# A change to a kernel

A Trainium2 kernel in Tile for eight cores. Each change is traced through the code before it is run; then its result is given, and at the end why.

## The inputs

From the reference program:

~~~python
kernel_name = 'mk_decoder_postln_d1_seqx_r4_97d4a1'
~~~

The reference program's inputs, by name, type and shape, before any split over the cores:

~~~text
x: bfloat16 [32, 128, 1024]
ctx_4096: bfloat16 [32, 128, 1024]
L0_attn_wq: bfloat16 [1024, 1024]
L0_attn_wk: bfloat16 [256, 1024]
L0_attn_wv: bfloat16 [256, 1024]
L0_attn_wo: bfloat16 [1024, 1024]
L0_xattn_weight: bfloat16 [128, 128, 3]
L0_ffn_A: bfloat16 [8, 16, 1024]
L0_ffn_B: bfloat16 [8, 1024, 16]
L0_ffn_Wr: bfloat16 [8, 1024]
L0_ffn_br: bfloat16 [8]
~~~

## The kernel

This version passes the check below.

~~~python
import math
import ml_dtypes
import numpy as np
from concourse import bass, mybir
from concourse.libnrt import PhysicalAddress, logical_to_physical_core_id
from concourse.kernels.custom_comms.operand import get_peer_info
B8 = ("core_a", "core_b", "hbm")
BF = mybir.dt.bfloat16
F32 = mybir.dt.float32
I32 = mybir.dt.int32
ACT = mybir.ActivationFunctionType
ALU = mybir.AluOpType
AX = mybir.AxisListType
ENG = mybir.EngineType
NB = 4
D = 1024
LN_EPS = 1e-5
COS_EPS = 1e-8
SCALE = 1.0 / math.sqrt(32.0)
HUGE = 3e38
SAFE = 1e18
G_BUFS = 9
HALVES = ((0, 0, 512), (1, 0, 512))
QUARTERS = ((0, 0, 256), (0, 256, 256), (1, 0, 256), (1, 256, 256))
def input_shard_spec():
    return {"x": (B8, None, None), "ctx_4096": (B8, None, None)}
def phys_of(logical):
    return PhysicalAddress.from_phys(logical_to_physical_core_id(logical))
def host_tables():
    ident = np.eye(128, dtype=np.float32)
    rot = np.zeros((128, 128), np.float32)
    for h in range(4):
        for d in range(16):
            rot[h * 32 + d, h * 32 + d + 16] = -1.0
            rot[h * 32 + d + 16, h * 32 + d] = 1.0
    up = np.arange(128)[None, :] >= np.arange(128)[:, None]
    mask_qk = np.where(up.T, HUGE, -HUGE).astype(np.float32)
    onehot = np.zeros((128, 64), np.float32)
    onehot[:, 31] = 1.0
    ones = np.ones((128, 128), np.float32)
    bf = np.concatenate([ident, rot.T, rot, mask_qk, ones, onehot], axis=1)
    inv = 1.0 / 10000.0 ** (np.arange(0, 32, 2, dtype=np.float32) / 32)
    fr = np.arange(128, dtype=np.float32)[:, None] * inv[None, :]
    emb = np.concatenate([fr, fr], axis=-1).T
    cs = np.concatenate([np.tile(np.cos(emb), (4, 1)), np.tile(np.sin(emb), (4, 1))], axis=1)
    return np.ascontiguousarray(bf.astype(ml_dtypes.bfloat16)), np.ascontiguousarray(cs.astype(np.float32))
def kernel(tc, ins, outs):
    nc = tc.nc
    x, ctx = ins["x"], ins["ctx_4096"]
    wq, wk, wv, wo = (ins["L0_attn_w" + s] for s in "qkvo")
    xw = ins["L0_xattn_weight"]
    fA, fB, fW, fb = (ins["L0_ffn_" + s] for s in ("A", "B", "Wr", "br"))
    out = outs[0]
    nc.scalar.preload_act_table_set("natural_log_exp_and_others")
    bf_np, cs_np = host_tables()
    bf_dram = nc.inline_tensor(bf_np, name="tab_bf")
    cs_dram = nc.inline_tensor(cs_np, name="tab_cs")
    with (
        tc.sbuf_pool(name="keep", bufs=1) as keep,
        tc.sbuf_pool(name="work", bufs=1) as work,
        tc.sbuf_pool(name="tiny", bufs=6) as tiny,
        tc.tile_pool(name="dram", bufs=1, space=bass.MemoryType.DRAM) as dram,
        tc.psum_pool(name="ps", bufs=1) as ps,
    ):
        replay = []
        def small(name):
            return ps.tile([128, 512], F32, tag="ol" if replay else "y", bufs=2 if replay else 4, name=name)
        def smallb(name):
            return ps.tile([128, 8, 128], BF, tag="y", bufs=4, name=name)
        def side(name, dtype=F32):
            return ps.tile([128, 512] if dtype == F32 else [128, 8, 128], dtype, tag="ol", bufs=2, name=name)
        def bank(name):
            return ps.tile([128, 512], F32, tag="sc", bufs=2, name=name)
        gath = [None, None, keep.tile([128, 7, D], BF, name="gath2")[:]]
        tails = [keep.tile([128, 7, D // 2], BF, name=f"tail{h}")[:] for h in range(2)]
        wr16 = dram.tile([16, D], BF, name="wr16")
        rnd = dram.tile([NB * D + 1], F32, name="rnd")
        simd = dram.tile([2, NB * D + 4], BF, name="simd")
        x_sb = keep.tile([128, NB, D], BF, name="x_sb")
        early = [keep.tile([128, 8 * D], BF, tag=f"early{k}", name=f"early{k}") for k in range(2)]
        wqT = early[0][:].rearrange("p (i c g m) -> p i c g m", i=8, c=2, g=4)
        xT = early[1][:, 0:4096].rearrange("p (i t) -> p i t", i=8)
        wkT = early[1][:, 4096:6144].rearrange("p (i t) -> p i t", i=8)
        wvT = early[1][:, 6144:8192].rearrange("p (i t) -> p i t", i=8)
        woT = keep.tile([128, 2, 4, D], BF, name="woT")
        kT = keep.tile([128, 2, 2, 512], BF, name="kT")
        V = keep.tile([128, NB, 256], BF, name="V")
        t1 = keep.tile([128, 2, 4, 512], BF, name="t1")
        t2 = keep.tile([128, 2, 4, 512], BF, name="t2")
        attnT = keep.tile([128, 2, 4, 512], BF, name="attnT")
        S = keep.tile([128, 3, NB, D], BF, name="S")
        AT = keep.tile([128, 8, 144], BF, name="AT")
        Bt = keep.tile([128, 128, 8], BF, name="Bt")
        Wc = keep.tile([128, 3, 128], BF, name="Wc")
        brow = keep.tile([1, 8], BF, name="brow")
        tb = keep.tile([128, 704], BF, name="tb")
        cs = keep.tile([128, 256], F32, name="cs")
        minus_half = keep.tile([128, 1], F32, name="minus_half")
        acc = keep.tile([128, NB, 12], F32, name="acc")
        flag = keep.tile([1, 1], I32, name="flag")
        x1 = [keep.tile([128, D], BF, name=f"x1_{b}") for b in range(NB)]
        x2 = [keep.tile([128, D], BF, name=f"x2_{b}") for b in range(NB)]
        ot = x1
        loT = [keep.tile([128, 128], BF, name=f"loT_{b}") for b in range(NB)]
        ident, rotT, rot, mask_qk, ones = (tb[:, i * 128:(i + 1) * 128] for i in range(5))
        onehot = tb[:, 640:704]
        cosb = cs[:, 0:128].unsqueeze(1).to_broadcast([128, 4, 128])
        sinb = cs[:, 128:256].unsqueeze(1).to_broadcast([128, 4, 128])
        def v4(ap):
            return ap.rearrange("p (b s) -> p b s", b=4)
        def bsl(b):
            return slice(b * 128, (b + 1) * 128)
        junk = keep.tile([128, 512], BF, name="junk")
        nc.vector.memset(junk[:], 0.0)
        nc.vector.memset(minus_half[:], -0.5)
        ln_eps = keep.tile([128, 1], F32, name="ln_eps")
        nc.vector.memset(ln_eps[:], LN_EPS)
        nc.sync.dma_start(out=tb[:, 0:128], in_=bf_dram[:, 0:128])
        for b in range(NB):
            nc.sync.dma_start(out=x_sb[:, b, :], in_=x[b, :, :])
        p = ps.tile([128, 512], F32, tag="ol", bufs=2, name="warm")
        for _ in range(9):
            nc.tensor.matmul(p[:], junk[:, 0:128], junk[:], start=True, stop=True)
        for c in range(2):
            nc.sync.dma_start_transpose(wkT[:, :, bsl(c)], wk[bsl(c), :])
        wq_parts = []
        def load_wq(c):
            for r in range(4):
                t = work.tile([128, D], BF, tag="g", bufs=G_BUFS, name="wqn")
                nc.sync.dma_start_transpose(t[:].rearrange("p (i o) -> p i o", i=8), wq[bsl(c * 4 + r), :])
                wq_parts.append(t)
        nc.sync.dma_start(out=cs[:], in_=cs_dram[:, :])
        nc.sync.dma_start(out=tb[:, 128:704], in_=bf_dram[:, 128:704])
        load_wq(0)
        for c in range(2):
            nc.sync.dma_start_transpose(wvT[:, :, bsl(c)], wv[bsl(c), :])
        e = [S[:, 0, b, :] for b in range(NB)]
        for b in range(NB):
            nc.sync.dma_start(out=e[b], in_=ctx[b, :, :])
        load_wq(1)
        for t in range(8):
            nc.sync.dma_start_transpose(woT[:, :, :, bsl(t)].rearrange("p c r o -> p (c r) o"), wo[bsl(t), :])
        xwn = work.tile([128, 128, 3], BF, name="xwn")
        nc.sync.dma_start(out=xwn[:], in_=xw[:, :, :])
        nc.sync.dma_start(out=brow[:], in_=fb[:].unsqueeze(0))
        for i in range(2):
            nc.sync.dma_start(out=wr16[i * 8:(i + 1) * 8, :], in_=fW[:, :])
        bn = work.tile([128, 8, 8, 16], BF, name="bn")
        nc.sync.dma_start(out=bn[:].rearrange("p h o r -> p h (o r)"),
                          in_=fB[:, :, :].rearrange("h (p o) r -> p h (o r)", o=8))
        nc.sync.dma_start_transpose(AT[:, :, 0:128], fA[:, :, :].rearrange("h r d -> (h r) d"))
        nc.sync.dma_start_transpose(AT[:, :, 128:144], wr16[:, :])
        for b in range(NB):
            p = smallb("xp")
            for i in range(8):
                nc.tensor.transpose(p[:, i, :], x_sb[:, b, bsl(i)], ident)
            (nc.scalar.copy if b % 2 else nc.vector.tensor_copy)(xT[:, :, bsl(b)], p[:])
        kps = []
        for c in range(2):
            p = small("kp")
            for i in range(8):
                nc.tensor.matmul(p[:], wkT[:, i, bsl(c)], xT[:, i, :], start=(i == 0), stop=(i == 7))
            kc = work.tile([128, 512], BF, tag="kc", bufs=2, name="kc")
            ks = work.tile([128, 512], BF, tag="ks", bufs=2, name="ks")
            nc.vector.tensor_mul(v4(kc[:]), v4(p[:]), cosb)
            nc.vector.tensor_mul(v4(ks[:]), v4(p[:]), sinb)
            kps.append((kc, ks))
        for c in range(2):
            kc, ks = kps[c]
            p1, p2 = small("k1"), small("k2")
            nc.tensor.matmul(p1[:], ident, kc[:], start=True, stop=False)
            nc.tensor.matmul(p1[:], rotT, ks[:], start=False, stop=True)
            nc.scalar.copy(kT[:, 0, c, :], p1[:])
            nc.tensor.matmul(p2[:], rot, kc[:], start=True, stop=False)
            nc.tensor.matmul(p2[:], ident, ks[:], start=False, stop=True)
            nc.scalar.copy(kT[:, 1, c, :], p2[:])
        def v_proj(b):
            p = small("vp")
            for i in range(8):
                nc.tensor.matmul(p[:, 0:256], xT[:, i, bsl(b)], wvT[:, i, :], start=(i == 0), stop=(i == 7))
            nc.scalar.copy(V[:, b, :], p[:, 0:256])
        def keep_warm(n):
            p = ps.tile([128, 512], F32, tag="ol", bufs=2, name="warm")
            for _ in range(n):
                nc.tensor.matmul(p[:], junk[:, 0:128], junk[:], start=True, stop=True)
        def q_proj(c, g):
            p = small("qp")
            for i in range(8):
                nc.tensor.matmul(p[:], wqT[:, i, c, g, :], xT[:, i, :], start=(i == 0), stop=(i == 7))
            nc.vector.tensor_mul(v4(t1[:, c, g, :]), v4(p[:]), cosb)
            nc.vector.tensor_mul(v4(t2[:, c, g, :]), v4(p[:]), sinb)
        def q_perm(c):
            for r in range(4):
                nc.vector.tensor_copy(wqT[:, :, c, :, r * 32:(r + 1) * 32],
                                      wq_parts[c * 4 + r][:].rearrange("p (i g d) -> p i g d", i=8, g=4))
        prods = []
        def products(b):
            e2, ed = S[:, 1, b, :], S[:, 2, b, :]
            prods.append((e2, ed))
            nc.scalar.activation(e2, e[b], ACT.Square)
            nc.vector.memset(ed[:, 0:1], 0.0)
            nc.vector.tensor_mul(ed[:, 1:D], e[b][:, 1:D], e[b][:, 0:D - 1])
        q_perm(0)
        for b in range(NB):
            products(b)
        for g in range(4):
            q_proj(0, g)
        probs = {}
        def att_scores(c, b, h):
            P = work.tile([128, 2, 4, 128], BF, tag="P", bufs=3, name="P")
            for j in range(2):
                r = h * 2 + j
                rs = slice(r * 32, (r + 1) * 32)
                sc = bank("sc")
                for v, t in ((0, t1), (1, t2)):
                    nc.tensor.matmul(v4(sc[:]), kT[rs, v, c, bsl(b)], t[rs, c, :, bsl(b)], start=(v == 0), stop=(v == 1))
                i = c * 4 + r
                nc.scalar.activation(P[:, j].rearrange("p g q -> p (g q)"), sc[:], ACT.Exp, scale=SCALE,
                                     accum_out=acc[:, b, i:i + 1])
                nc.gpsimd.affine_select(out=P[:, j], in_=P[:, j], pattern=[[0, 4], [1, 128]], compare_op=ALU.is_ge,
                                        fill=0.0, base=0, channel_multiplier=-1)
            probs[c, b, h] = P
        def att_values(c, b, h):
            P = probs.pop((c, b, h))
            ol = ps.tile([128, 2, 2, 128], F32, tag="ol", bufs=2, name="ol")
            for u in (1, 0):
                for j in range(2):
                    hv = (c * 4 + h * 2 + j) * 32
                    lhs = ones[:, 0:32] if u else V[:, b, hv:hv + 32]
                    for g in range(4):
                        nc.tensor.matmul(ol[g * 32:(g + 1) * 32, u, j, :], lhs, P[:, j, g, :],
                                         start=True, stop=True)
            lr = work.tile([128, 2, 128], F32, tag="lr", name="lr")
            nc.scalar.activation(lr[:], ol[:, 1], ACT.Ln)
            rr = work.tile([128, 2, 128], F32, tag="rr", bufs=2, name="rr")
            nc.scalar.activation(rr[:], lr[:], ACT.Exp, scale=-1.0, accum_out=acc[:, b, 8 + c * 2 + h:9 + c * 2 + h])
            nc.vector.tensor_mul(attnT[:, c, h * 2:h * 2 + 2, bsl(b)], ol[:, 0], rr[:])
        def attention_true_max(c, b):
            bs, cd = bass.ds(b * 128, 128), bass.ds(c, 1)
            tt = work.tile([128, 2, 4, 128], BF, tag="g", bufs=G_BUFS, name="tt")
            kv = work.tile([128, 3, 128], BF, tag="kc", bufs=2, name="kv")
            for v, t in ((0, t1), (1, t2)):
                nc.vector.tensor_copy(tt[:, v], t[:, cd, :, bs].rearrange("p o g s -> p (o g) s"))
            nc.vector.tensor_copy(kv[:, 0:2, :], kT[:, :, cd, bs].rearrange("p v o s -> p (v o) s"))
            nc.vector.tensor_copy(kv[:, 2, :], V[:].rearrange("p b n -> p (b n)")[:, bass.ds(b * 256 + c * 128, 128)])
            ol = bank("olm")
            for r in range(4):
                rs = slice(r * 32, (r + 1) * 32)
                s = side("sm")
                for g in range(4):
                    for v in range(2):
                        nc.tensor.matmul(s[:, bsl(g)], tt[rs, v, g, :], kv[rs, v, :], start=(v == 0), stop=(v == 1))
                sm = work.tile([128, 4, 128], F32, tag="g", bufs=G_BUFS, name="sm")
                nc.vector.tensor_tensor(sm[:], v4(s[:]), mask_qk.unsqueeze(1).to_broadcast([128, 4, 128]), ALU.min)
                m = tiny.tile([128, 4], F32, tag="m", name="m")
                nc.vector.tensor_reduce(m[:], sm[:], axis=AX.X, op=ALU.max)
                nm = tiny.tile([128, 4], F32, tag="nmx", name="nmx")
                nc.vector.tensor_scalar(nm[:], m[:], -SCALE, None, ALU.mult)
                pm = work.tile([128, 4, 128], BF, tag="P", bufs=3, name="pm")
                z = tiny.tile([128, 4], F32, tag="zx", name="zx")
                for g in range(4):
                    nc.scalar.activation(pm[:, g, :], sm[:, g, :], ACT.Exp, bias=nm[:, g:g + 1], scale=SCALE,
                                         accum_out=z[:, g:g + 1])
                rz = tiny.tile([128, 4], F32, tag="rzx", name="rzx")
                nc.vector.reciprocal(rz[:], z[:])
                nc.vector.tensor_mul(pm[:], pm[:], rz[:].unsqueeze(2).to_broadcast([128, 4, 128]))
                pt = side("pt", BF)
                for g in range(4):
                    nc.tensor.transpose(pt[:, g, :], pm[:, g, :], ident)
                pts = work.tile([128, 512], BF, tag="ks", bufs=2, name="pts")
                nc.vector.tensor_copy(v4(pts[:]), pt[:, 0:4, :])
                for g in range(4):
                    nc.tensor.matmul(ol[g * 32:(g + 1) * 32, bsl(r)], kv[:, 2, rs], pts[:, bsl(g)],
                                     start=True, stop=True)
            nc.vector.tensor_copy(attnT[:, cd, :, bs].rearrange("p o r s -> p (o r) s"), v4(ol[:]))
        live = {}
        def stats(key, h):
            d = live[key]
            if "st" not in d:
                d["st"] = tiny.tile([128, 2, 6], F32, tag="st", name="st")
            nc.vector.bn_stats(d["st"][:, h, :], d["y"][h][:])
        def norm_scale(key, on_act=False):
            d = live[key]
            if "mv" not in d:
                d["mv"] = tiny.tile([128, 2], F32, tag="mv", name="mv")
                d["rs"] = tiny.tile([128, 1], F32, tag="rs", name="rs")
            nc.vector.bn_aggr(d["mv"][:], d["st"][:])
            lv = tiny.tile([128, 1], F32, tag="lv", name="lv")
            d["nb_on"] = nc.vector if on_act else nc.gpsimd
            if on_act:
                nc.scalar.activation(lv[:], d["mv"][:, 1:2], ACT.Ln, bias=ln_eps[:])
                nc.scalar.activation(d["rs"][:], lv[:], ACT.Exp, scale=-0.5)
                return
            nc.vector.tensor_scalar(lv[:], d["mv"][:, 1:2], LN_EPS, None, ALU.add)
            nc.gpsimd.tensor_tensor(d["rs"][:], lv[:], minus_half[:], ALU.pow)
        def norm_apply(key, dst, cuts=HALVES, on_act=False):
            d = live.pop(key)
            mv, rs, y = d["mv"], d["rs"], d["y"]
            nb = tiny.tile([128, 1], F32, tag="nb", name="nb")
            d["nb_on"].tensor_scalar(nb[:], mv[:, 0:1], rs[:], -1.0, ALU.mult, ALU.mult)
            for k, (h, c0, n) in enumerate(cuts):
                src, to = y[h][:, c0:c0 + n], dst[:, h * 512 + c0:h * 512 + c0 + n]
                if k % 2 == 0 and not on_act:
                    nc.vector.tensor_scalar(to, src, mv[:, 0:1], rs[:], ALU.subtract, ALU.mult)
                else:
                    nc.scalar.activation(to, src, ACT.Identity, bias=nb[:], scale=rs[:])
        def stage_a(b, step):
            key = ("A", b)
            if step in "xy":
                h = "xy".index(step)
                d = live.setdefault(key, {"y": []})
                if h == 1:
                    stats(key, 0)
                if len(d["y"]) == h:
                    d["y"].append(small("y1"))
                y = d["y"][h]
                hs = slice(h * 512, (h + 1) * 512)
                nc.tensor.matmul(y[:], ident, x_sb[:, b, hs], start=True, stop=False)
                for i in range(8):
                    nc.tensor.matmul(y[:], attnT[:, i // 4, i % 4, bsl(b)], woT[:, i // 4, i % 4, hs],
                                     start=False, stop=(i == 7))
            elif step == "m":
                stats(key, 1)
                norm_scale(key, on_act=b == NB - 1)
            else:
                norm_apply(key, x1[b])
        def stage_b(b, step):
            key = ("B", b)
            if step == "x":
                if key not in live:
                    y = [small("y2a"), small("y2b")]
                    g = [work.tile([128, D], BF, tag="g", bufs=G_BUFS, name=f"g{k}") for k in range(3)]
                    live[key] = {"y": y, "g": g}
                y, g = live[key]["y"], live[key]["g"]
                nc.vector.tensor_mul(g[1][:], x1[b][:], S[:, 1, b, :])
                for h in range(2):
                    hs = slice(h * 512, (h + 1) * 512)
                    nc.tensor.matmul(y[h][:], ident, x1[b][:, hs], start=True, stop=False)
                for h in range(2):
                    hs = slice(h * 512, (h + 1) * 512)
                    nc.tensor.matmul(y[h][:], Wc[:, 1, :], g[1][:, hs], start=False, stop=False)
                for k in (0, 2):
                    eng = nc.gpsimd if k == 2 and b >= 2 else nc.vector
                    eng.tensor_mul(g[k][:], x1[b][:], S[:, k, b, :])
            elif step == "y":
                y, g = live[key]["y"], live[key]["g"]
                for h in range(2):
                    a0 = 1 if h == 0 else 0
                    a1 = 512 if h == 0 else 511
                    nc.tensor.matmul(y[h][:, a0:512], Wc[:, 0, :], g[0][:, h * 512 + a0 - 1:h * 512 + 511],
                                     start=False, stop=False)
                    nc.tensor.matmul(y[h][:, 0:a1], Wc[:, 2, :], g[2][:, h * 512 + 1:h * 512 + 1 + a1],
                                     start=False, stop=True)
            elif step == "m":
                stats(key, 0)
                stats(key, 1)
                norm_scale(key, on_act=b >= 1)
            else:
                norm_apply(key, x2[b])
        def stage_c(b, step):
            key = ("C", b)
            if step == "x":
                p = side("x2p", BF)
                for i in range(8):
                    nc.tensor.transpose(p[:, i, :], x2[b][:, bsl(i)], ident)
                if key not in live:
                    live[key] = work.tile([128, D], BF, tag="g", bufs=G_BUFS, name="x2T")
                x2T = live[key]
                if b < NB - 1:
                    nc.scalar.copy(x2T[:].rearrange("p (i s) -> p i s", i=8), p[:])
                else:
                    nc.vector.tensor_copy(v4(x2T[:, 0:512]), p[:, 0:4, :])
                    nc.scalar.copy(v4(x2T[:, 512:1024]), p[:, 4:8, :])
            elif step == "y":
                x2T = live[key]
                f = side("f1")
                for i in range(8):
                    nc.tensor.matmul(f[:, 0:136], x2T[:, bsl(i)], AT[:, i, 0:136], start=(i == 0), stop=False)
                nc.tensor.matmul(f[:, 128:136], ones[0:1, :], brow[:], start=False, stop=True)
                nm = tiny.tile([128, 1], F32, tag="nm", name="nm")
                nc.vector.tensor_reduce(nm[:], f[:, 128:136], axis=AX.X, op=ALU.max, negate=True)
                ex = tiny.tile([128, 8], F32, tag="ex", name="ex")
                z = tiny.tile([128, 1], F32, tag="z", name="z")
                nc.scalar.activation(ex[:], f[:, 128:136], ACT.Exp, bias=nm[:], accum_out=z[:])
                live[key] = f, ex, z
            else:
                f, ex, z = live.pop(key)
                rz = tiny.tile([128, 1], F32, tag="rz", name="rz")
                nc.vector.reciprocal(rz[:], z[:])
                lo_ = work.tile([128, 8, 16], BF, tag="lo", bufs=2, name="lo")
                nc.vector.scalar_tensor_tensor(lo_[:], f[:, 0:128].rearrange("p (h r) -> p h r", h=8), rz[:],
                                               ex[:].unsqueeze(2).to_broadcast([128, 8, 16]), ALU.mult, ALU.mult)
                p = side("lop", BF)
                nc.tensor.transpose(p[:, 0, :], lo_[:].rearrange("p h r -> p (h r)"), ident)
                nc.vector.tensor_copy(loT[b][:], p[:, 0, :])
        def stage_e(b, step):
            key = ("E", b)
            if step == "w":
                if key not in live:
                    live[key] = {"y": [small("y3a"), small("y3b")] if b == NB - 1 else [bank("y3a"), bank("y3b")]}
                for h in range(2):
                    hs = slice(h * 512, (h + 1) * 512)
                    nc.tensor.matmul(live[key]["y"][h][:], ident, x2[b][:, hs], start=True, stop=False)
            elif step == "x":
                for h in range(2):
                    hs = slice(h * 512, (h + 1) * 512)
                    nc.tensor.matmul(live[key]["y"][h][:], loT[b][:], Bt[:].rearrange("p a b -> p (a b)")[:, hs],
                                     start=False, stop=True)
            elif step == "m":
                stats(key, 0)
                stats(key, 1)
                norm_scale(key, on_act=True)
            else:
                norm_apply(key, ot[b], cuts=QUARTERS if b == NB - 1 else HALVES, on_act=b < 2)
        def guard():
            lm = tiny.tile([128, 1], F32, tag="lm", name="lm")
            nc.vector.tensor_reduce(lm[:], acc[:], axis=AX.XY, op=ALU.max)
            bad = tiny.tile([128, 1], BF, tag="bad", name="bad")
            nc.vector.tensor_scalar(bad[:], lm[:], SAFE, None, ALU.is_gt)
            pf = ps.tile([128, 512], F32, tag="ol", bufs=2, name="pf")
            nc.tensor.matmul(pf[0:1, 0:1], ones[:, 0:1], bad[:], start=True, stop=True)
            nc.vector.tensor_copy(flag[:], pf[0:1, 0:1])
        sims = {}
        def column_sums():
            pss = sims["pss"] = small("pss")
            for j in range(2):
                for q in range(8):
                    for b in range(NB):
                        nc.tensor.matmul(pss[b * 32:(b + 1) * 32, j * 128:(j + 1) * 128], onehot[:, 31 - q:63 - q],
                                         prods[b][j][:, bsl(q)], start=(q == 0 and j == 0), stop=(q == 7),
                                         skip_group_check=True)
        def similarities():
            pss = sims["pss"]
            ss = work.tile([128, 256], F32, name="ss")
            nc.vector.tensor_copy(ss[:], pss[:, 0:256])
            lg = work.tile([128, 128], F32, name="lg")
            nc.vector.tensor_scalar(lg[:], ss[:, 0:128], COS_EPS * COS_EPS, None, ALU.max)
            nc.scalar.activation(lg[:], lg[:], ACT.Ln)
            rn = work.tile([128, 128], F32, name="rn")
            nc.scalar.activation(rn[:], lg[:], ACT.Exp, scale=-0.5)
            rns = work.tile([128, 128], F32, name="rns")
            nc.gpsimd.memset(rns[:], 0.0)
            zz = work.tile([1, 2], F32, name="zz")
            nc.gpsimd.memset(zz[:], 0.0)
            zb = work.tile([1, 8], BF, name="zb")
            nc.gpsimd.memset(zb[:], 0.0)
            nc.sync.dma_start(out=rnd[0:1].unsqueeze(0), in_=zz[:, 0:1])
            nc.sync.dma_start(out=simd[:, 0:1].rearrange("j o -> o j"), in_=zb[:, 0:2])
            nc.sync.dma_start(out=simd[:, NB * D + 1:NB * D + 4].unsqueeze(0),
                              in_=zb[:, 0:6].rearrange("o (j f) -> o j f", j=2))
            def flat(t, off, b):
                return t[off + b * D:off + (b + 1) * D].rearrange("(q t) -> q t", t=128)
            for b in range(NB):
                nc.sync.dma_start(out=flat(rnd, 1, b), in_=rn[b * 32:b * 32 + 8, :])
            for b in range(NB):
                nc.sync.dma_start(out=rns[b * 32:b * 32 + 8, :], in_=flat(rnd, 0, b))
            sim = work.tile([128, 2, 128], BF, name="sim")
            tmp = work.tile([128, 2, 128], F32, name="tmp")
            nc.gpsimd.tensor_mul(tmp[:, 1, :], ss[:, 0:128], rn[:])
            nc.gpsimd.tensor_mul(sim[:, 1, :], tmp[:, 1, :], rn[:])
            nc.gpsimd.tensor_mul(tmp[:, 0, :], ss[:, 128:256], rn[:])
            nc.gpsimd.tensor_mul(sim[:, 0, :], tmp[:, 0, :], rns[:])
            for b in range(NB):
                nc.sync.dma_start(out=simd[:, 1 + b * D:1 + (b + 1) * D].rearrange("j (q t) -> q j t", t=128),
                                  in_=sim[b * 32:b * 32 + 8])
            for k in (1, 0, 2):
                lo = 0
                for j in range(3):
                    hi = next((c for c in range(128) if (3 * c + k) // 128 > j), 128)
                    off = 2 - k + (1 if j == 2 else 0)
                    src = simd[j % 2, off:off + NB * D]
                    nc.sync.dma_start(out=S[lo:hi, k, :, :].rearrange("p b f -> p (b f)"),
                                      in_=src.partition_broadcast(hi - lo))
                    lo = hi
        def small_weights():
            bn2 = work.tile([128, 8, 8, 16], BF, name="bn2")
            nc.vector.tensor_copy(bn2[:], bn[:].rearrange("p h o r -> p o h r"))
            p = smallb("bp")
            for i in range(8):
                nc.tensor.transpose(p[:, i, :], bn2[:, i].rearrange("p h r -> p (h r)"), ident)
            nc.vector.tensor_scalar(Bt[:].rearrange("p a b -> p b a"), p[:], 16.0, None, ALU.mult)
            p = smallb("xwp")
            for k in range(3):
                nc.tensor.transpose(p[:, k, :], xwn[:, :, k], ident)
            nc.vector.tensor_copy(Wc[:], p[:, 0:3, :])
        done = []
        def run(text):
            for t in text.split():
                done.append(t)
                kind, n = t[0], int(t[1])
                if kind in "SP":
                    (att_scores if kind == "S" else att_values)(n, int(t[2]), "ab".index(t[3]))
                elif kind in "ABCE":
                    {"A": stage_a, "B": stage_b, "C": stage_c, "E": stage_e}[kind](n, t[2])
                elif kind == "Q":
                    q_proj(1, n)
                elif kind == "Y":
                    column_sums()
                elif kind == "G":
                    guard()
                elif kind == "T":
                    similarities()
                elif kind == "W":
                    small_weights()
                elif kind == "V":
                    v_proj(n)
                elif kind == "J":
                    keep_warm(n)
        q_perm(1)
        def finish(b):
            parts = [(b, 0, gath[b])] if b < NB - 1 else [(b, 0, tails[0]), (b + 1, 512, tails[1])]
            for arm in tc.SwitchCoreId(engines=[ENG.Pool, ENG.SP], n=128):
                r = arm.logical % 8
                if r == 0:
                    if b == 0:
                        cc.wait_entry_barrier(synchronizes=gath + tails)
                    ov = out[:, :, :].rearrange("(r b) p f -> b p r f", b=NB)
                    for _, lo, g in parts:
                        hi = lo + D // len(parts)
                        nc.sync.dma_start(out=ov[b, :, 0, lo:hi], in_=ot[b][:, lo:hi])
                    inc = 0
                    for q in range(1, 8):
                        peer = get_peer_info(phys_of(arm.logical + q), arm.pa)
                        inc += peer.peer_dma_mask.bit_count()
                    for k, lo, g in parts:
                        cc.wait_inc(cc.sems[k], inc, acquire=[g])
                        nc.sync.dma_start(out=ov[b, :, 1:8, lo:lo + D // len(parts)], in_=g)
                else:
                    peer = get_peer_info(arm.pa, phys_of(arm.logical - r))
                    for k, lo, g in parts:
                        cc.remote_dma(g[:, r - 1, :], ot[b][:, lo:lo + D // len(parts)], remote_sem=cc.sems[k],
                                      pid=peer.peer_pid, routing_id=peer.peer_routing_id,
                                      dma_engine_mask=peer.peer_dma_mask)
        def check_sums():
            fv = nc.values_load(flag[0:1, 0:1], min_val=0, max_val=128)
            with tc.If(fv > 0):
                with tc.For_i(0, NB, 1, hint_engines=()) as b:
                    with tc.For_i(0, 2, 1, hint_engines=()) as c:
                        attention_true_max(c, b)
                replay.append(True)
                run(" ".join(sorted((t for t in done if t[0] in "ABCE"), key=lambda t: (t[1], t[0]))))
                replay.pop()
        with tc.manual_schedule(engines={ENG.PE}):
            run("V0 S00a Y0 T0 V1 S00b V2 P00a S01a V3 P00b Q0 S01b P01a Q1 Q2 P01b S02a Q3")
            for b in range(2):
                t = keep.tile([128, 8 * D], BF, tag=f"early{b}", name=f"gath{b}")
                gath[b] = t[:, 0:7 * D].rearrange("p (r f) -> p r f", r=7)
            with tc.collective(replica_groups=[list(range(8))], shared_outs=gath + tails, sems=5) as cc:
                run("S02b P02a S10a W0 P02b S10b J2 P10a S11a J2 P10b S11b A0x P11a S12a A0y P11b S12b A0m A1x P12a "
                    "S03a A0n A1y P12b S03b B0x A1m P03a S13a B0y A1n P03b S13b A2x B0m P13a B0n A2y P13b B1x A2m C0x G0 B1y A2n")
                check_sums()
                run("C0y A3x B1m B1n C0z E0w E0x E0m C1x B2x E0n")
                finish(0)
                run("C1y B2y B2m A3y C1z E1w E1x B2n A3m E1m C2x A3n E1n")
                finish(1)
                run("B3x C2y B3y C2z E2w E2x E2m B3m E2n B3n")
                finish(2)
                run("J1 C3x C3y E3w J1 C3z J1 E3x E3m E3n")
                finish(3)
~~~

## The check

Each version is built for the chip and then run in the instruction-level simulator with its race detector on. The run must end, and the outputs must be finite and agree with the reference within bounds. A version can fail by a data race, a semaphore race, a deadlock, NaN or inf, wrong values, a read of memory that it has not written, or a refusal by the build. The simulator fills memory that was never written with NaN and refuses most reads of bytes that still belong to an earlier tile. Tile gives a tile its slot at its first write; tiles of one tag take their slots in the order in which the code first writes them, while other ready work may be reordered; a deadlock over slots is found when the kernel is built.

## Change 1, to the kernel above

~~~diff
--- before.py
+++ after.py
@@ -326,23 +326,32 @@
                 norm_apply(key, x1[b])
         def stage_b(b, step):
             key = ("B", b)
+            if step in "gx":
+                if key not in live:
+                    live[key] = {"g": [work.tile([128, D], BF, tag="g", bufs=G_BUFS, name=f"g{k}") for k in range(3)],
+                                 "early": step == "g"}
+                g = live[key]["g"]
+                if step == "g" or not live[key]["early"]:
+                    nc.vector.tensor_mul(g[1][:], x1[b][:], S[:, 1, b, :])
             if step == "x":
-                if key not in live:
-                    y = [small("y2a"), small("y2b")]
-                    g = [work.tile([128, D], BF, tag="g", bufs=G_BUFS, name=f"g{k}") for k in range(3)]
-                    live[key] = {"y": y, "g": g}
-                y, g = live[key]["y"], live[key]["g"]
-                nc.vector.tensor_mul(g[1][:], x1[b][:], S[:, 1, b, :])
+                if "y" not in live[key]:
+                    live[key]["y"] = [small("y2a"), small("y2b")]
+                y = live[key]["y"]
                 for h in range(2):
                     hs = slice(h * 512, (h + 1) * 512)
                     nc.tensor.matmul(y[h][:], ident, x1[b][:, hs], start=True, stop=False)
                 for h in range(2):
                     hs = slice(h * 512, (h + 1) * 512)
                     nc.tensor.matmul(y[h][:], Wc[:, 1, :], g[1][:, hs], start=False, stop=False)
-                for k in (0, 2):
-                    eng = nc.gpsimd if k == 2 and b >= 2 else nc.vector
-                    eng.tensor_mul(g[k][:], x1[b][:], S[:, k, b, :])
-            elif step == "y":
+            if step == "h" or step == "x" and not live[key]["early"]:
+                g = live[key]["g"]
+                nc.vector.tensor_mul(g[0][:], x1[b][:], S[:, 0, b, :])
+                cut = D if b < 2 else 0 if b == 2 else 514
+                if cut > 0:
+                    nc.vector.tensor_mul(g[2][:, 0:cut], x1[b][:, 0:cut], S[:, 2, b, 0:cut])
+                if cut < D:
+                    nc.gpsimd.tensor_mul(g[2][:, cut:D], x1[b][:, cut:D], S[:, 2, b, cut:D])
+            if step == "y":
                 y, g = live[key]["y"], live[key]["g"]
                 for h in range(2):
                     a0 = 1 if h == 0 else 0
@@ -355,7 +364,7 @@
                 stats(key, 0)
                 stats(key, 1)
                 norm_scale(key, on_act=b >= 1)
-            else:
+            elif step == "n":
                 norm_apply(key, x2[b])
         def stage_c(b, step):
             key = ("C", b)
@@ -547,13 +556,13 @@
                 gath[b] = t[:, 0:7 * D].rearrange("p (r f) -> p r f", r=7)
             with tc.collective(replica_groups=[list(range(8))], shared_outs=gath + tails, sems=5) as cc:
                 run("S02b P02a S10a W0 P02b S10b J2 P10a S11a J2 P10b S11b A0x P11a S12a A0y P11b S12b A0m A1x P12a "
-                    "S03a A0n A1y P12b S03b B0x A1m P03a S13a B0y A1n P03b S13b A2x B0m P13a B0n A2y P13b B1x A2m C0x G0 B1y A2n")
+                    "S03a A0n A1y P12b S03b B0x A1m P03a S13a B0y A1n P03b S13b A2x B0m P13a B0n A2y P13b B1x A2m C0x G0 B1y A2n B2g")
                 check_sums()
-                run("C0y A3x B1m B1n C0z E0w E0x E0m C1x B2x E0n")
+                run("C0y A3x B1m B1n B2h C0z E0w E0x E0m C1x A3y E0n")
                 finish(0)
-                run("C1y B2y B2m A3y C1z E1w E1x B2n A3m E1m C2x A3n E1n")
+                run("C1y B2x B2y C1z E1w E1x A3m B2m E1m A3n B2n E1n")
                 finish(1)
-                run("B3x C2y B3y C2z E2w E2x E2m B3m E2n B3n")
+                run("B3x B3y C2x C2y B3m B3n C2z J1 C3x E2w E2x E2m C3y E2n")
                 finish(2)
-                run("J1 C3x C3y E3w J1 C3z J1 E3x E3m E3n")
+                run("E3w J1 C3z J1 E3x E3m E3n")
                 finish(3)
~~~

### Trace

1. Hunks in order.
 - `stage_b`, top: a new step `g`. The three `g` tiles (pool `work`, tag `g`, `G_BUFS = 9`) are made at `g` or `x` and stored with an `early` flag. `g[1]` is multiplied at `g`, or at `x` when not early.
 - `x`: the `y` pair (tag `y`, 4 PSUM banks) is made when `"y" not in live[key]`.
 - `h` (or a non-early `x`): `g[0]` on Vector, `g[2]` split at `cut` between Vector and GpSimd.
 - `else:` becomes `elif step == "n"`.
 - Schedule: `B2g` precedes `check_sums()`, `B2h` follows it. Among others, A3y, B2x, B2y, A3m, C2x, B3y, C3x, C3y and E2w move.

2. Which branches does each letter reach? `g`: first block only. `h`: only the product block. `x`: first block, the y block, and the products if not early. `y`, `m`, `n`: the first test fails, the products test short-circuits before `live[key]["early"]`, and the final chain takes the right arm. With the old `else`, `x`, `g` and `h` would have fallen into `norm_apply`; `elif step == "n"` prevents that.

3. Who writes each `g` before its reader?
 - b=0, b=1: `early` is False, `cut = 1024`, so Vector writes all three tiles at `x`.
 - b=2: `g[1]` at B2g, `g[0]` at B2h on Vector, `g[2]` at B2h with `cut = 0`, GpSimd over 0:1024. B2x reads `g[1]` and B2y the other two, both in a later run.
 - b=3: no `B3g`, so `early` is False. Vector writes `g[2]` 0:514, GpSimd 514:1024. B3y reads `g[2]` 1:513 and 513:1024, so the second read crosses the cut, but the two writes cover every column and Tile orders the matmul after both. Offset 514 in bf16 is byte 1028, element aligned. All operands are SBUF, so GpSimd may take them.

4. Does the replay in `check_sums` handle a half-done B2? `done` now holds B2g. The stable sort gives A0, B0, C0x, A1, B1x, B1y, A2x…A2n, B2g. At B2g the key is live, so the same tiles are reused and `g[1]` is recomputed from the rewritten `x1[2]`. `g[0]`, `g[2]` and the `y` pair do not exist in memory yet and are computed after the If. At B1x the key is live with `early` False and its `y` present, so all three products are redone. No stale product survives.

5. Can tag `g` run out of nine slots around the If? Slots come at the first write. Holders on entry: B1's three (the replay touches them), C0's `x2T`, and B2's `g[1]`: five. B2's `g[0]` and `g[2]` are first written at B2h, so they hold none.
 - In the loop, `tt` plus `sm` bring it to 7, with two more slots for rotation.
 - Replayed B0x takes three: 8 of 9, released after B0y.
 - After the If: C0 `x2T`, B2's three, C1 `x2T` make 5; B3's three make 8 even if nothing had been freed. C2 and C3 `x2T` come after B2y and C0y have released theirs.
 Counting from the `tile()` call would give 7 + 3 = 10, but that is not when a slot is given.

6. Tag `y`, four banks, in PE order. On leaving the If, B1 holds two. A3x takes a third. A3y may take the fourth. B2x needs two, freed by B1n, whose work sits earlier and needs no later PE instruction. B3x needs two from A3 or B2: A3m, A3n, B2m, B2n all precede it, and their matmuls (A3y, B2y) are earlier on PE. E3w needs two: A3 and B2 are both gone by then, and B3n precedes it too. No cycle.

7. Tag `ol`, two banks. C1x, C1y, C1z, then C2x, C2y, C2z, J1, C3x, C3y, J1, C3z, J1. At C2z `f1` holds one and `lop` takes the bank of C2's `x2p`, already copied out. J1 takes `f1`'s after the `lo_` product; C3x takes `lop`'s after the `loT` copy; C3y takes the warm bank, which has no reader. The next J1 takes C3's `x2p` bank after its copies, and C3z takes that warm bank. Each wait is on earlier work.

8. Tag `sc`: E1w waits for E0n, E2w for E1n; both precede it. E3 uses `y`.

9. Data order of the moved steps. C2x needs `x2[2]` from B2n, in the previous run. B3x needs `x1[3]` from A3n, also previous. C3x needs `x2[3]` from B3n, before it. E2w and E2x need `x2[2]` and `loT[2]`, ready after C2z. E3w needs B3n, E3x needs C3z. A3y needs `attnT` of block 3, written in the first run and, if the If is taken, again in `check_sums()`, which is before it.

10. `ot = x1`: does an output overwrite an input still needed? E2n writes `x1[2]` after B2g, B2h and B2x in code order; E1n follows B1; E3n follows B3x. Tile orders those write-after-reads, the GpSimd reader included.

11. Accumulation groups. The Trainium skill's PSUM page says a `first_mm` clears bits over the whole bank of its quadrants, so an interleaved group in the same bank and quadrants would lose sums. A3's, B2's, C's and E's open groups each have their own tile of one bank, so C1x between A3x and A3y disturbs nothing.

12. Small tiles: A3's `st` is written at A3y and aggregated at A3m, with B2's and E1's `st` behind it; six buffers suffice. `live[("B", 2)]` carries `y` before `stats`. In `finish`, each call still follows its `E{b}n`; GpSimd work after `finish(1)` (B3's part) waits for A3n, and no peer's send waits for that work on core 0.

13. Weighing: no unordered access, no slot cycle, no unwritten read found. The riskiest new access is B2's `g[1]` held across the If with its siblings unwritten; the reuse under `if key not in live` and `elif step == "n"`, with eight of nine slots, close it. The forecast is that the version passes.

Verdict before the run: it passes the check (chance of passing: 88 in 100).

### Result

The version deadlocked.

~~~text
concourse.bass_interp.DeadlockException: Deadlock detected!
Tile tt_1300 (needed by I-1286, BassTileLoopBlock from kernel.py::546) is waiting for a slot of tag 'g' of pool 'work' (bufs=9); only 5 of that tag's slots are held (by g0_1222, g1_1223, g1_1268, g2_1224, x2T_1250), but this control-flow block can't start until as many are free as its body uses.
If the tiles on a line above must be live at the same time, raise bufs= for their tag or give some of them another tag.
Core 0 deadlocked waiting for tile slot tt_1300 (space=SB, bytes=262144, tag=Some("g_work_99")) in instruction I-1286
Core 0, ins I-1449, InstMatmult from kernel.py::318 deadlocked waiting for instruction I-1286, BassTileLoopBlock from kernel.py::546 to start in instruction I-1449
Core 0, ins I-1449, InstMatmult from kernel.py::318 deadlocked waiting for instruction I-1437, InstMatmult from kernel.py::269 to start in instruction I-1449
Core 0, ins I-1450, InstMatmult from kernel.py::320 deadlocked waiting for instruction I-1447, InstTensorCopy from kernel.py::275 to complete in instruction I-1450
Core 0, ins I-1450, InstMatmult from kernel.py::320 deadlocked waiting for instruction I-1449, InstMatmult from kernel.py::318 to start in instruction I-1450
Core 0, ins I-1450, InstMatmult from kernel.py::320 deadlocked waiting for instruction I-1437, InstMatmult from kernel.py::269 to start in instruction I-1450
Core 0, ins I-1451, InstMatmult from kernel.py::320 deadlocked waiting for instruction I-1447, InstTensorCopy from kernel.py::275 to complete in instruction I-1451
Core 0, ins I-1451, InstMatmult from kernel.py::320 deadlocked waiting for instruction I-1450, InstMatmult from kernel.py::320 to start in instruction I-1451
Core 0, ins I-1451, InstMatmult from kernel.py::320 deadlocked waiting for instruction I-1437, InstMatmult from kernel.py::269 to start in instruction I-1451
Core 0, ins I-1452, InstMatmult from
~~~

## Trying a fix

The message says that loop block I-1286 cannot start: `tt_1300` lacks a slot of tag `g` while five of nine are held. Recounted, the holders are B1's `g0_1222`, `g1_1223`, `g2_1224`, C0's `x2T_1250` and B2's `g1_1268`. As the message puts it, this loop block needs as many slots free as its body uses. `attention_true_max` makes one `tt` and, over `r`, four `sm`: five. Before the change 4 + 5 = 9 fitted; `B2g` ahead of `check_sums()` makes 5 + 5 = 10. Step 5 counted only `tt` plus one `sm` as needed. The later wait lines follow from this; the last is cut. The body must use at most four slots. One `sm` made before the `r` loop lowers it to two, keeps `B2g` early and takes no more SBUF. Tag `P` also has four tiles, but nothing holds its slots there.

~~~diff
--- before.py
+++ after.py
@@ -244,4 +244,5 @@
             nc.vector.tensor_copy(kv[:, 0:2, :], kT[:, :, cd, bs].rearrange("p v o s -> p (v o) s"))
             nc.vector.tensor_copy(kv[:, 2, :], V[:].rearrange("p b n -> p (b n)")[:, bass.ds(b * 256 + c * 128, 128)])
+            sm = work.tile([128, 4, 128], F32, tag="g", bufs=G_BUFS, name="sm")
             ol = bank("olm")
             for r in range(4):
@@ -251,5 +252,4 @@
                     for v in range(2):
                         nc.tensor.matmul(s[:, bsl(g)], tt[rs, v, g, :], kv[rs, v, :], start=(v == 0), stop=(v == 1))
-                sm = work.tile([128, 4, 128], F32, tag="g", bufs=G_BUFS, name="sm")
                 nc.vector.tensor_tensor(sm[:], v4(s[:]), mask_qk.unsqueeze(1).to_broadcast([128, 4, 128]), ALU.min)
                 m = tiny.tile([128, 4], F32, tag="m", name="m")
~~~

The loop body now needs two slots of `g`, so 5 + 2 = 7 of nine; the replayed B0 then needs three, 5 + 3 = 8. Each `r` rewrites `sm` only after the four Exp activations of the previous `r` have read it, which Tile orders, and no earlier read waits on that write. The main risk is a second fault in the moved schedule after the If, hidden so far; the recount of tags `y`, `ol` and `sc` finds none. Chance of passing: 87 in 100.

The patched version passed the check.

The run confirms that the patched build finds its slots and passes the check; it was not run on a chip. It does not prove the body's exact former need of five, or test a smaller cut. The patch cures the fault for the check and keeps `B2g` early. It gives up overlap in the fallback loop: each `r` must finish reading `sm` before the next rewrites it. A separate tag for `sm` would be another place to mend, if SBUF has room.

## Why change 1 failed

The deciding rule comes from the message: a control-flow block "can't start until as many are free as its body uses". Releases that have to wait for the block cannot help it start. The unrolled `for r in range(4)` was already there in the passing kernel; it was protected because B2 held nothing of `g` at the If, which left exactly enough slots.

On a chip. The build stops while the instructions are being ordered, so no program exists and nothing reaches a chip.

The trace in hindsight. Step 5 went wrong. It counted the holders on entry correctly, then wrote "In the loop, `tt` plus `sm` bring it to 7, with two more slots for rotation." That assumed that a loop body can rotate through whatever slots happen to be free, as straight-line code does.

A control-flow block is scheduled as a discrete unit, which should have prompted a count of the whole body against the free slots. Running that count on the passing kernel shows no spare slot, so one more tile held across the If was the thing to test.

Step 13 repeated the error with "eight of nine slots", the figure for the replayed B0x and not for the loop. Its finding of no slot cycle falls with step 5. In the patched version the loop reaches the 7 that step 5 gave.

To carry over. When a change makes a tile live across a Tile control-flow block that, like this loop, uses none of the tiles already holding slots, count every tile of that tag used in the block's body, each trip of an unrolled Python loop included, up to the tag's `bufs`, and compare the total with the slots still free on entry. The cap matters: this body also makes four `pm` tiles of tag `P`, which has only three slots, and the passing kernel's loop still starts, because nothing holds a slot of `P` there.
